# TensorE expert loop: order of the two halves in the second FFN product, and where the last-item flag is loaded

A Trainium2 kernel in raw Bass, reviewed for correctness before it was run.

## The reference

~~~python
import numpy as np
import jax
import jax.numpy as jnp
def _softmax(x, axis=-1):
    return jax.nn.softmax(x, axis=axis)
def _gelu(x):
    return jax.nn.gelu(x, approximate=True)
def _silu(x):
    return jax.nn.silu(x)
def _sigmoid(x):
    return jax.nn.sigmoid(x)
def _layernorm(x, axis=-1, eps=1e-05):
    m = jnp.mean(x, axis=axis, keepdims=True)
    v = jnp.var(x, axis=axis, keepdims=True)
    return (x - m) / jnp.sqrt(v + eps)
def _scatter_add(tgt, idx, src, axis=0):
    return tgt.at[idx].add(src)
def _segment_sum(src, seg, n):
    return jax.ops.segment_sum(src, seg, n)
kernel_name = 'mk_xattn_ffn_d1_seqx_r4_f427bd'
def setup_inputs(seed: int=0):
    np.random.seed(seed)
    _w = jnp.asarray
    def _rec_inputs():
        import jax
        import jax.numpy as jnp
        _rk = jax.random.key(seed)
        x = -0.0002928 + 1 * jax.random.normal(jax.random.fold_in(_rk, 1), (16, 128, 256), jnp.float32)
        _lenS = 128 - jax.random.randint(jax.random.fold_in(_rk, 7), (16,), 0, max(1, 128 // 4) + 1, jnp.int32)
        _lenS2 = 128 - jax.random.randint(jax.random.fold_in(_rk, 8), (16,), 0, max(1, 128 // 4) + 1, jnp.int32)
        _ctx_1024P = jax.random.normal(jax.random.fold_in(_rk, 11), (16, 16, 256), jnp.float32)
        _ctx_1024c = jax.random.dirichlet(jax.random.fold_in(_rk, 511), 0.3 * jnp.ones((16,), jnp.float32), (16, 128))
        _ctx_1024t = jnp.einsum('bsk,bkd->bsd', _ctx_1024c, _ctx_1024P)
        _ctx_1024t = _ctx_1024t * jax.lax.rsqrt(jnp.mean(jnp.square(_ctx_1024t)) + 1e-12) * 0.953939
        ctx_1024 = -1.39393e-06 + 0.999914 * (_ctx_1024t + 0.3 * jax.random.normal(jax.random.fold_in(_rk, 611), (16, 128, 256), jnp.float32))
        return (x, ctx_1024)
    x, ctx_1024 = _rec_inputs()
    def _L0_xattn_setup():
        import jax, jax.numpy as jnp
        import numpy as np
        EMBED = 256
        HEADS = 16
        HIDDEN = 256
        HEAD_DIM = EMBED // HEADS
        key = jax.random.key(seed)
        ks = jax.random.split(key, 9)
        s = 1.0 / np.sqrt(HIDDEN)
        return {'q': jax.random.normal(ks[0], (2, 512, HIDDEN), jnp.float32), 'k': jax.random.normal(ks[1], (2, 512, HIDDEN), jnp.float32), 'v': jax.random.normal(ks[2], (2, 512, HIDDEN), jnp.float32), 'wq': jax.random.normal(ks[3], (HIDDEN, EMBED), jnp.float32) * s, 'bq': jax.random.normal(ks[4], (EMBED,), jnp.float32) * s, 'wk': jax.random.normal(ks[5], (HIDDEN, EMBED), jnp.float32) * s, 'bk': jax.random.normal(ks[6], (EMBED,), jnp.float32) * s, 'wv': jax.random.normal(ks[7], (HIDDEN, EMBED), jnp.float32) * s, 'bv': jax.random.normal(ks[8], (EMBED,), jnp.float32) * s}
    _L0_xattn_all = _L0_xattn_setup()
    _L0_xattn_in = {k: v for k, v in _L0_xattn_all.items() if k in ('wq', 'bq', 'wk', 'bk', 'wv', 'bv')}
    del _L0_xattn_all
    def _L0_ffn_setup():
        import jax, jax.numpy as jnp
        import numpy as np
        N_EMBED = 256
        FFN_HIDDEN = 1024
        NUM_EXPERTS = 8
        TOP_K = 2
        key = jax.random.key(seed)
        ks = jax.random.split(key, 8)
        d, f, E = (N_EMBED, FFN_HIDDEN, NUM_EXPERTS)
        s_d = 1.0 / np.sqrt(d)
        s_f = 1.0 / np.sqrt(f)
        return {'x': jax.random.normal(ks[0], (2, 512, d), dtype=jnp.float32), 'Wg': jax.random.uniform(ks[1], (d, E), jnp.float32, -s_d, s_d), 'bg': jax.random.uniform(ks[2], (E,), jnp.float32, -s_d, s_d), 'W1': jax.random.uniform(ks[3], (E, d, f), jnp.float32, -s_d, s_d), 'b1': jax.random.uniform(ks[4], (E, f), jnp.float32, -s_d, s_d), 'W2': jax.random.uniform(ks[5], (E, f, d), jnp.float32, -s_f, s_f), 'b2': jax.random.uniform(ks[6], (E, d), jnp.float32, -s_f, s_f)}
    _L0_ffn_all = _L0_ffn_setup()
    _L0_ffn_in = {k: v for k, v in _L0_ffn_all.items() if k in ('Wg', 'bg', 'W1', 'b1', 'W2', 'b2')}
    del _L0_ffn_all
    return {'x': x, 'ctx_1024': ctx_1024, 'L0_xattn_wq': _L0_xattn_in['wq'], 'L0_xattn_bq': _L0_xattn_in['bq'], 'L0_xattn_wk': _L0_xattn_in['wk'], 'L0_xattn_bk': _L0_xattn_in['bk'], 'L0_xattn_wv': _L0_xattn_in['wv'], 'L0_xattn_bv': _L0_xattn_in['bv'], 'L0_ffn_Wg': _L0_ffn_in['Wg'], 'L0_ffn_bg': _L0_ffn_in['bg'], 'L0_ffn_W1': _L0_ffn_in['W1'], 'L0_ffn_b1': _L0_ffn_in['b1'], 'L0_ffn_W2': _L0_ffn_in['W2'], 'L0_ffn_b2': _L0_ffn_in['b2']}
def reference(x, ctx_1024, L0_xattn_wq, L0_xattn_bq, L0_xattn_wk, L0_xattn_bk, L0_xattn_wv, L0_xattn_bv, L0_ffn_Wg, L0_ffn_bg, L0_ffn_W1, L0_ffn_b1, L0_ffn_W2, L0_ffn_b2):
    import jax
    import jax.numpy as jnp
    def _L0_xattn_ref(q, k, v, wq, bq, wk, bk, wv, bv):
        import jax, jax.numpy as jnp
        import numpy as np
        EMBED = 256
        HEADS = 16
        HIDDEN = 256
        HEAD_DIM = EMBED // HEADS
        B = q.shape[0]
        def split_heads(x):
            return x.reshape(B, -1, HEADS, HEAD_DIM).transpose(0, 2, 1, 3)
        qh = split_heads(q @ wq + bq)
        kh = split_heads(k @ wk + bk)
        vh = split_heads(v @ wv + bv)
        scale = 1.0 / np.sqrt(HEAD_DIM).astype(np.float32)
        scores = jnp.einsum('bhqd,bhkd->bhqk', qh, kh) * scale
        probs = jax.nn.softmax(scores, axis=-1)
        out = jnp.einsum('bhqk,bhkd->bhqd', probs, vh)
        return out.transpose(0, 2, 1, 3).reshape(B, -1, EMBED)
    def _L0_ffn_ref(x, Wg, bg, W1, b1, W2, b2):
        import jax, jax.numpy as jnp
        import numpy as np
        N_EMBED = 256
        FFN_HIDDEN = 1024
        NUM_EXPERTS = 8
        TOP_K = 2
        gate_scores = jax.nn.softmax(x @ Wg + bg, axis=-1)
        topk_scores, topk_idx = jax.lax.top_k(gate_scores, TOP_K)
        topk_scores = topk_scores / (jnp.sum(topk_scores, axis=-1, keepdims=True) + 1e-08)
        onehot = jax.nn.one_hot(topk_idx, NUM_EXPERTS, dtype=x.dtype)
        combine_w = jnp.einsum('bsk,bske->bse', topk_scores, onehot)
        output = jnp.zeros_like(x)
        for e in range(NUM_EXPERTS):
            h = jax.nn.gelu(x @ W1[e] + b1[e])
            y = h @ W2[e] + b2[e]
            output = output + y * combine_w[..., e:e + 1]
        return output
    x = x + _L0_xattn_ref(_layernorm(x, axis=-1), ctx_1024, ctx_1024, L0_xattn_wq, L0_xattn_bq, L0_xattn_wk, L0_xattn_bk, L0_xattn_wv, L0_xattn_bv)
    x = x + _L0_ffn_ref(_layernorm(x, axis=-1), L0_ffn_Wg, L0_ffn_bg, L0_ffn_W1, L0_ffn_b1, L0_ffn_W2, L0_ffn_b2)
    return x
_drawn_inputs = setup_inputs
def setup_inputs(seed=0):
    import zlib
    import numpy as np
    out = dict(_drawn_inputs(seed))
    spreads = {}
    factors = {'L0_xattn_bq': 3.251, 'L0_xattn_bk': 8.0, 'L0_ffn_b1': 6.962, 'L0_ffn_b2': 4.934}
    for name, (base, spread) in spreads.items():
        noise = np.random.default_rng([zlib.crc32(name.encode()), seed]).standard_normal(out[name].shape)
        drawn = base * np.exp(spread * noise) if base else spread * noise
        out[name] = jnp.asarray(drawn.astype(out[name].dtype))
    for name, factor in factors.items():
        out[name] = (out[name] * factor).astype(out[name].dtype)
    return out
~~~

## The kernel before

This version passed the check below.

Parts that the change does not touch are left out, as marked.

~~~python
from contextlib import ExitStack
import concourse.bass as bass
from concourse import mybir
P = 128
ALU = mybir.AluOpType
ACT = mybir.ActivationFunctionType
AX_X = mybir.AxisListType.X
F32 = mybir.dt.float32
F32R = mybir.dt.float32r
F16 = mybir.dt.float16
BF16 = mybir.dt.bfloat16
I32 = mybir.dt.int32
def build_xattn_moe(nc, x, ctx_in, wq, bq, wk, bk, wv, bv, wg, bg, w1, b1, w2, b2, out):
    NB, S, D = x.shape
    NE, _, F = w1.shape
    HEADS = 16
    HD = D // HEADS
    DC = D // P
    FC = F // P
    HC = HEADS // DC
    GH = 4
    NG = HEADS // GH
    VW = 32
    U = 4
    NU = NB // U
    N = NB * S
    TPE = N // P
    ITEM = 2 * P
    ROW = D + NE
    SKIP = 2 * N
    SCALE = 1.0 / HD ** 0.5
    TOPK = 2
# ... lines 33 to 39 left out
    table = nc.dram_tensor("token_table", [N, ROW], F32).ap()
    table_v = table.rearrange("(b s) d -> b s d", s=S)
    with ExitStack() as stack:
        def sb(name, shape, dt=F32):
            return stack.enter_context(nc.sbuf_tensor(name, shape, dt))
        def sem(name):
            return stack.enter_context(nc.semaphore(name))
# ... lines 47 to 65 left out
        NBR = NE * FC + 2 * DC
# ... lines 67 to 132 left out
        items = sb("items", [P, NE], I32)
        more_items = sb("more_items", [P, NE], I32)
        tiles_of = sb("tiles_of", [P, NE], I32)
        last_full = sb("last_full", [P, NE], I32)
        w1_raw = [sb(f"w1_raw{i}", [P, DC, F]) for i in range(2)]
        w2_raw = [sb(f"w2_raw{i}", [P, FC, D]) for i in range(2)]
        w1_hi = [sb(f"w1_hi{i}", [P, DC, F], F32R) for i in range(2)]
        w2_hi = [sb(f"w2_hi{i}", [P, FC, D], F32R) for i in range(2)]
        w1_lo = [sb(f"w1_lo{i}", [P, DC, F], F32R) for i in range(2)]
        w2_lo = [sb(f"w2_lo{i}", [P, FC, D], F32R) for i in range(2)]
        get_idx = sb("get_idx", [P, 2], I32)
        put_new = sb("put_new", [P, 2], I32)
# ... lines 145 to 150 left out
        cw_now = sb("cw_now", [P, 2, NE])
        xT_hi = sb("xT_hi", [P, DC, ITEM], F32R)
        xT_lo = sb("xT_lo", [P, DC, ITEM], F32R)
        act_table = sb("act_table", [P, 1])
        bias_now = [sb(f"bias_now{i}", [P, FC]) for i in range(2)]
        h_chunk = sb("h_chunk", [P, 4, ITEM])
        assert FC * ITEM == DC * HC * P
        hT_hi, hT_lo = (k[:].rearrange("p c h n -> p (c h n)").rearrange("p (f n) -> p f n", f=FC)
                        for k in (kmask_hi, kmask_lo))
        yb = sb("yb", [P, 2, D])
# ... lines 161 to 163 left out
        ps = stack.enter_context(nc.psum_tensor("ps", [P, 8, 512], F32))
        PT, OB, MB = 4, 6, 7
        LG = D
        RK = LG + U * NE
        IDS = 512 - NE * TPE
# ... lines 169 to 237 left out
        h_sb = sem("hidden_pairs_split")
        y_ps = sem("y_in_psum")
        y_b = sem("y_biased")
        y_s = sem("y_scaled")
# ... lines 242 to 246 left out
        def wait_alone(eng, signal, value):
            if not isinstance(value, int):
                if eng.engine not in wait_registers:
                    wait_registers[eng.engine] = eng.alloc_register(f"wait_value_{len(wait_registers)}")
                eng.reg_mov(wait_registers[eng.engine], value)
                value = wait_registers[eng.engine]
            eng.wait_ge(consts, 1)
            eng.wait_ge(signal, value)
        def groups(eng, body):
            body(0, False)
            with eng.Fori(1, NU - 1) as q:
                body(q, False)
            body(NU - 1, True)
        @block.sync
        def _(sp):
# ... lines 262 to 273 left out
            def store_cw(q):
                sp.wait_ge(cw_s, q + 1)
                sp.dma_start(table_v[bass.ds(q * U, U), :, D:ROW].rearrange("b s e -> s b e"),
                             cw[:]).then_inc(cw_out, 16)
            def body(q, last):
                for u in range(U):
                    b = q * U + u
                    sp.wait_ge(x1_s, b + 1)
                    sp.dma_start(out_v[bass.ds(b, 1)].rearrange("o s d -> (o s) d"), x1[:]).then_inc(x1_out, 16)
                    sp.wait_ge(xn2_s, b + 1)
                    sp.dma_start(table_v[bass.ds(b, 1), :, 0:D].rearrange("o s d -> (o s) d"),
                                 xn2[:]).then_inc(xn2_out, 16)
                    if not (last and u >= U - 3):
                        sp.wait_ge(xcT_ps, b + 2)
                        sp.dma_start(ctx_sb[(u + 1) % 2][:], ctx_in[bass.ds(b + 3, 1)].rearrange("o s d -> (o s) d")
                                     ).then_inc(ctx_s[(u + 1) % 2], 16)
                    if u == 3 and not (isinstance(q, int) and q == 0):
# ... lines 291 to 296 left out
            sp.wait_ge(gat, 32)
            with sp.Fori(0, NE // 2 - 1) as pair:
                for par in range(2):
                    sp.wait_ge(lo1_done, pair * 2 + (par + 1))
                    sp.wait_ge(lo2_done, pair * 2 + (par + 1))
                    e = pair * 2 + (par + 2)
                    sp.dma_start(w1_raw[par][:], w1_v[bass.ds(e, 1)].rearrange("o p c f -> (o p) c f")
                                 ).then_inc(w_in[par], 16)
                    sp.dma_start(w2_raw[par][:], w2_v[bass.ds(e, 1)].rearrange("o p c d -> (o p) c d")
                                 ).then_inc(w_in[par], 16)
            sp.wait_ge(lists, 1)
            done = sp.alloc_register("sp_items_done")
            sp.reg_mov(done, 0)
            for e in range(NE):
                n = sp.value_load(items[0:1, e:e + 1], min_val=2, max_val=N // ITEM)
                sp.reg_add(done, done, n)
            total = sp.snap(done)
            wait_alone(sp, put_s, (total + 3) * 32)
        @block.tensor
        def _(pe):
            def rank_group(q):
                pe.wait_ge(pick_s, q + 1)
                rk = ps[:, PT + 1, RK:RK + U * NE]
                pk = picked[:].rearrange("p u e -> p (u e)")
                pe.matmul(rk, earlier[:], pk, start=True, stop=False)
                for d in range(1, U):
                    pe.matmul(rk[:, d * NE:], ones_bf[:], pk[:, :(U - d) * NE], start=False, stop=False)
                for u in range(U):
                    m = pe.matmul(rk[:, u * NE:(u + 1) * NE], ones_bf[:], run[:], start=False, stop=(u == U - 1))
                m.then_inc(rank_ps, 1)
            def place_ids(q):
                pe.wait_ge(hot_s_done, q + 1)
                for k in range(TOPK * U):
                    m = pe.matmul(ps[:, PT + 1, IDS:512], hot_s[:, k, :], hot_c[:, k, :],
                                  start=(k == 0), stop=(k == TOPK * U - 1))
                m.then_inc(ids_ps, 1)
# ... lines 333 to 362 left out
            def scores(b, banks=range(NG)):
                for g in banks:
                    c, first = g * DC // NG, g % (NG // DC) * GH
                    pe.wait_ge(kmask_s, b * DC + c + 1)
                    k_hi, k_lo = (k[:, c, first:first + GH, :] for k in (kmask_hi, kmask_lo))
                    pe.matmul(ps[:, g, :], qk_lo[:, c, :], k_hi, start=True, stop=False)
                    pe.matmul(ps[:, g, :], qk_hi[:, c, :], k_lo, start=False, stop=False)
                    pe.matmul(ps[:, g, :], qk_hi[:, c, :], k_hi, start=False, stop=True).then_inc(s_ps, 1)
            def logits(b, u):
                for c in range(DC):
                    m = pe.matmul(ps[:, PT + 1, LG + u * NE:LG + (u + 1) * NE], xn2T[:, c, :], wg_sb[:, c, :],
                                  start=(c == 0), stop=(c == DC - 1))
                m.then_inc(lg_ps, 1)
# ... lines 376 to 380 left out
            def turn_probs(b, g):
# ... lines 382 to 386 left out
                for i in range(GH):
                    m = pe.transpose(ps[:, PT + g % 2, i * P:(i + 1) * P], probs[:, g * GH + i, :], ident[:])
                m.then_inc(pT_ps, 1)
            def times_v(b, g, more1):
# ... lines 391 to 395 left out
                for i in range(GH):
                    m = pe.matmul(ps[i * VW:(i + 1) * VW, OB, g * P:(g + 1) * P],
                                  v_ext[:, g * GH + i, :], pT[:, g % 2, i, :], start=True, stop=True,
                                  tile_position=(0, i * VW))
                m.then_inc(pv_s, 1)
            def body(q, last):
                for u in range(U):
# ... lines 403 to 425 left out
                    for g in range(NG):
                        m = pe.transpose(ps[:, PT, g * P:(g + 1) * P], oT_sb[:, g, :], ident[:])
                    m.then_inc(o_ps, 1)
                    if more1:
                        scores(b + 1, [1])
                    if more2:
                        project_qk(b + 2)
                    if more1:
                        scores(b + 1, range(2, NG))
                    if last and u == U - 1:
                        place_ids(q)
                        pe.wait_ge(ids_s, NU)
                    pe.wait_ge(xn2_s, b + 1)
                    for c in range(DC):
                        m = pe.transpose(ps[:, PT + 1, c * P:(c + 1) * P], xn2[:, c * P:(c + 1) * P], ident[:])
                    m.then_inc(xn2T_ps, 1)
            pe.wait_ge(consts, 1)
            pe.wait_ge(small_in, 48)
            pe.transpose(ps[:, PT, 0:NBR], bias_rows[:], ident[0:NBR, 0:NBR]).then_inc(bias_ps, 1)
            turn_inputs(0, 0, 1)
            project_qk(0)
            project_v(0)
            turn_inputs(1, 1, 1)
            scores(0)
            project_qk(1)
            groups(pe, body)
            pe.wait_ge(xn2T_sb, NB)
            logits(NB - 1, U - 1)
            rank_group(NU - 1)
            pe.wait_ge(run_s, 1)
            pe.matmul(ps[:, PT, 0:NE], ones_bf[:], picks[:], start=True, stop=True).then_inc(cnt_ps, 1)
            place_ids(NU)
            g = pe.alloc_register("pe_item")
            pe.reg_mov(g, 1)
            chunks = pe.alloc_register("pe_chunks")
            pe.reg_mov(chunks, 0)
            pairs = pe.alloc_register("pe_pairs")
            pe.reg_mov(pairs, 0)
            def turn_item(k):
                pe.wait_ge(gat, k * 32)
                pe.wait_ge(xt_sb, k)
                for half in range(2):
                    for c in range(DC):
                        m = pe.transpose(ps[:, OB, c * ITEM + half * P:c * ITEM + (half + 1) * P],
                                         rows[half][:, c * P:(c + 1) * P], ident[:])
                m.then_inc(xt_ps, 1)
            flag = pe.alloc_register("pe_last_full")
            def first_product(par, k, hc):
                pe.wait_ge(xt_hi, k)
                for f in range(FC):
                    if f >= 4:
                        pe.wait_ge(h_act, hc + f - 3)
                    hidden = ps[:, f % 4, 0:ITEM]
                    w_hi, w_lo = (w[par][:, :, f * P:(f + 1) * P] for w in (w1_hi, w1_lo))
                    for c in range(DC):
                        pe.matmul(hidden, w_hi[:, c, :], xT_hi[:, c, :], start=(c == 0), stop=False)
                        pe.matmul(hidden, w_lo[:, c, :], xT_hi[:, c, :], start=False, stop=False)
                    if f == 0:
                        pe.wait_ge(xt_sb, k + 1)
                    for c in range(DC):
                        m = pe.matmul(hidden, w_hi[:, c, :], xT_lo[:, c, :], start=False, stop=(c == DC - 1))
                    m.then_inc(h_ps, 1)
            def second_product(par, half, hp):
                for f in range(FC):
                    if f % 2 == 0:
                        pe.wait_ge(h_sb, hp + f // 2 + 3)
                    y = ps[:, PT + half, 0:D]
                    h_hi_f, h_lo_f = (h[:, f, half * P:(half + 1) * P] for h in (hT_hi, hT_lo))
                    pe.matmul(y, h_lo_f, w2_hi[par][:, f, :], start=(f == 0), stop=False)
                    pe.matmul(y, h_hi_f, w2_lo[par][:, f, :], start=False, stop=False)
                    m = pe.matmul(y, h_hi_f, w2_hi[par][:, f, :], start=False, stop=(f == FC - 1))
                return m
            def item(pair, par, full=None):
                if full is not None:
                    pe.reg_mov(flag, full)
                k = pe.snap(g)
                hp = pe.snap(pairs)
                first_product(par, k, pe.snap(chunks))
                turn_item(k + 1)
                pe.wait_ge(lo2_done, pair * 2 + (par + 1))
                pe.wait_ge(y_s, k + 1)
                if full is None:
                    second_product(par, 1, hp)
                else:
                    with pe.If_ne(flag, 0):
                        second_product(par, 1, hp)
                second_product(par, 0, hp).then_inc(y_ps, 1)
                pe.reg_add(g, g, 1)
                pe.reg_add(chunks, chunks, FC)
                pe.reg_add(pairs, pairs, FC // 2)
            pe.wait_ge(lists, 1)
            turn_item(1)
            with pe.Fori(0, NE // 2) as pair:
                for par in range(2):
                    n = pe.value_load(more_items[0:1, bass.ds(pair * 2 + par, 1)], min_val=1,
                                      max_val=N // ITEM - 1)
                    wait_alone(pe, lo1_done, pair * 2 + (par + 1))
                    with pe.Fori(0, n) as _i:
                        item(pair, par)
                    full = pe.value_load(last_full[0:1, bass.ds(pair * 2 + par, 1)], min_val=0, max_val=1)
                    item(pair, par, full)
        @block.scalar
        def _(act):
            act.dma_start(bias_rows[0:NE * FC, :], b1.rearrange("e (f p) -> (e f) p", p=P)).then_inc(small_in, 16)
            act.dma_start(bias_rows[NE * FC:NE * FC + DC, :], bq.rearrange("(c p) -> c p", p=P)).then_inc(small_in, 16)
            act.dma_start(bias_rows[NE * FC + DC:NBR, :], bk.rearrange("(c p) -> c p", p=P)).then_inc(small_in, 16)
            act.dma_start(wv_sb[:], wv.rearrange("(c p) n -> p c n", p=P)).then_inc(wv_in, 16)
            act.dma_start(wg_sb[:], wg.rearrange("(c p) n -> p c n", p=P)).then_inc(wv_in, 16)
            act.dma_start(bv_bc[:], bv.partition_broadcast(P)).then_inc(bcast_in, 16)
            act.dma_start(bg_bc[:], bg.partition_broadcast(P)).then_inc(bcast_in, 16)
            def copy_xcT(b):
                act.wait_ge(xcT_ps, b + 1)
                act.copy(xcT[:], ps[:, MB, :].rearrange("p (j n) -> p j n", j=2 * DC)).then_inc(xcT_sb, 1)
            def round_weights(par, loads):
                act.wait_ge(w_in[par], loads)
                act.copy(w1_hi[par][:], w1_raw[par][:])
                act.copy(w2_hi[par][:], w2_raw[par][:]).then_inc(hi_done, 1)
            def router_exp(q):
                act.wait_ge(lg_s, q + 1)
                act.activation(ex[:], lgs[:], ACT.Exp).then_inc(ex_s, 1)
            def round_qk(b):
                act.wait_ge(qk_sb, b + 1)
                if not (isinstance(b, int) and b == 0):
                    act.wait_ge(kmask_s, b * DC)
                    act.wait_ge(s_ps, b * NG)
                act.copy(qk_hi[:], qkT[:]).then_inc(qk_hi_s, 1)
            def exp_probs(b, groups_of_heads=range(NG)):
                for g in groups_of_heads:
                    act.wait_ge(max_s, b * NG + g + 1)
                    for h in range(g * GH, (g + 1) * GH):
                        m = act.activation(probs[:, h, :], ps[:, g, (h % GH) * P:(h % GH + 1) * P], ACT.Exp,
                                           bias=negmax[:, h:h + 1])
                    m.then_inc(exp_s, 1)
            def body(q, last):
                for u in range(U):
                    b = q * U + u
                    for g in range(1, NG):
                        act.wait_ge(pT_ps, b * NG + g + 1)
                        if g >= 2:
                            act.wait_ge(pv_s, b * NG + g - 1)
                        act.copy(pT[:, g % 2, :, :], ps[:, PT + g % 2, :].rearrange("p (i n) -> p i n", i=GH)
                                 ).then_inc(pT_act, 1)
                    act.wait_ge(pv_s, (b + 1) * NG)
                    act.copy(oT_sb[:], ps[:, OB, :].rearrange("p (g n) -> p g n", g=NG)).then_inc(o_sb, 1)
                    if not (last and u >= U - 2):
                        copy_xcT(b + 2)
                    if not (last and u >= U - 1):
                        exp_probs(b + 1, range(NG // 2))
                    act.wait_ge(xn2T_ps, b + 1)
                    act.copy(xn2T[:], ps[:, PT + 1, 0:D].rearrange("p (c n) -> p c n", c=DC)).then_inc(xn2T_sb, 1)
                    if not (last and u >= U - 2):
                        round_qk(b + 2)
# ... lines 578 to 591 left out
            router_exp(NU - 1)
            g = act.alloc_register("act_chunks")
            act.reg_mov(g, 0)
            def gelu_item(par):
                k = act.snap(g)
                for f in range(FC):
                    act.wait_ge(h_ps, k + f + 1)
                    if f % 2 == 0:
                        act.wait_ge(h_sb, act.snap(p) + f // 2 + 1)
                    act.activation(h_chunk[:, f % 4, :], ps[:, f % 4, 0:ITEM], ACT.Gelu_apprx_tanh,
                                   bias=bias_now[par][:, f:f + 1]).then_inc(h_act, 1)
                act.reg_add(g, g, FC)
                act.reg_add(p, p, FC // 2)
            def expert(e, pair, par, last):
                n = act.value_load(more_items[0:1, bass.ds(e, 1)], min_val=1, max_val=N // ITEM - 1)
                act.wait_ge(bias_s, e + 1)
                gelu_item(par)
                if not last:
                    round_weights(1 - par, (pair + par + 1) * 32)
                with act.Fori(0, n) as _i:
                    gelu_item(par)
            p = act.alloc_register("act_pairs")
            act.reg_mov(p, 0)
            act.activation(act_table[:], head_mask[:, 0:1], ACT.Gelu_apprx_tanh)
            act.wait_ge(lists, 1)
            with act.Fori(0, NE // 2 - 1) as pair:
                for par in range(2):
                    expert(pair * 2 + par, pair, par, False)
            for par in range(2):
                expert(NE - 2 + par, NE // 2 - 1, par, par == 1)
        @block.vector
        def _(dve):
            ROUTE_STEPS = 31
            PER_GROUP = 4 * U + ROUTE_STEPS
            FIRST_GROUP = 4 * U + (NU - 2) * (2 * U + 1)
            step = [0]
            base = [0]
            def did(m):
                step[0] += 1
                m.then_inc(dve_step, 1)
            def settle(own=False):
                if own:
                    wait_alone(dve, dve_step, base[0] + step[0])
                else:
                    dve.wait_ge(dve_step, base[0] + step[0])
            def ln1_stats(first, end):
# ... lines 638 to 644 left out
                dve.tensor_scalar(vare[:, first:end], mv[:, first:end, 1:2].rearrange("p b o -> p (b o)"),
                                  1e-5, None, ALU.add).then_inc(stats_done, 1)
            def normalise(b):
                dve.wait_ge(rstd_done, b // U + 1 if isinstance(b, int) and b < 2 * U else NU)
                if isinstance(b, int) and b == 0:
                    pass
                else:
                    dve.wait_ge(xcT_ps, b)
                dve.tensor_scalar(xn[:], x_all[:, bass.ds(b, 1), :].rearrange("p o d -> p (o d)"),
                                  mean[:, bass.ds(b, 1)], rstd[:, bass.ds(b, 1)],
                                  ALU.subtract, ALU.mult).then_inc(xn_done, 1)
            def copy_qk(b):
# ... lines 657 to 659 left out
                dve.tensor_tensor(qkT[:], ps[:, OB, :].rearrange("p (j n) -> p j n", j=2 * DC),
                                  bias_cols[:, NE * FC:NBR].unsqueeze(2).to_broadcast([P, 2 * DC, P]),
                                  ALU.add).then_inc(qk_sb, 1)
            def split_qk(b):
# ... lines 664 to 673 left out
            def row_max(b, g):
# ... lines 675 to 677 left out
                dve.tensor_reduce(negmax[:, g * GH:(g + 1) * GH],
                                  ps[:, g, :].rearrange("p (h n) -> p h n", h=GH),
                                  AX_X, ALU.max, negate=True).then_inc(max_s, 1)
            def body(q, last):
                step[0] = 0
                base[0] = first_steps + (0 if isinstance(q, int) and q == 0 else
                                         q * PER_GROUP + FIRST_GROUP - PER_GROUP)
                for u in range(U):
# ... lines 686 to 692 left out
                    dve.wait_ge(pT_ps, b * NG + 1)
                    dve.tensor_copy(pT[:, 0, :, :], ps[:, PT, :].rearrange("p (i n) -> p i n", i=GH)
                                    ).then_inc(pT_dve, 1)
                    if more1:
# ... lines 697 to 708 left out
                    dve.wait_ge(o_ps, b + 1)
                    o_v = ps[:, PT, :].rearrange("p (h w) -> p h w", w=VW)
                    did(dve.reciprocal(inv_sum[:], o_v[:, :, HD:HD + 1].rearrange("p h o -> p (h o)")))
                    settle()
# ... lines 713 to 715 left out
                    if not (isinstance(q, int) and q == 0 and u == 0):
                        dve.wait_ge(x1_out, b * 16)
                    dve.tensor_tensor(x1[:], att[:], x_all[:, bass.ds(b, 1), :].rearrange("p o d -> p (o d)"),
                                      ALU.add).then_inc(x1_s, 1)
                    dve.wait_ge(x1_s, b + 1)
                    did(dve.bn_stats(stats2[:], x1[:]))
                    settle(own=True)
                    did(dve.bn_aggr(mv2[:], stats2[:]))
                    settle()
                    dve.tensor_scalar(vare2[:], mv2[:, 1:2], 1e-5, None, ALU.add).then_inc(var2_s, 1)
                    if more1:
                        row_max(b + 1, 1)
# ... lines 728 to 738 left out
            def read_logits(b, u):
                dve.wait_ge(lg_ps, b + 1)
                dve.tensor_tensor(lg[:, u, :], ps[:, PT + 1, LG + u * NE:LG + (u + 1) * NE], bg_bc[:], ALU.add
                                  ).then_inc(lg_read, 1)
            def bc(ap):
# ... lines 744 to 822 left out
            def route_ranks(q):
                dve.wait_ge(rank_ps, q + 2)
                rk = ps[:, PT + 1, RK:RK + U * NE].rearrange("p (u e) -> p u e", u=U)
                for k in range(TOPK):
                    m = dve.tensor_tensor(ohr[:, k], onehot[:, k], rk, ALU.mult)
# ... lines 828 to 841 left out
            def route_split():
                did(dve.tensor_scalar(tile_i[:], rank_i[:], 7, None, ALU.arith_shift_right))
                did(dve.tensor_scalar(slot_i[:], rank_i[:], P - 1, None, ALU.bitwise_and))
                settle()
            def route_columns():
# ... lines 847 to 860 left out
            def one_hots(q, k, first, end):
                for u in range(first, end):
                    dve.tensor_scalar(hot_s[:, k * U + u, :], iota_s[:], slot_f[:, k, u:u + 1], None, ALU.is_equal)
                    m = dve.tensor_scalar(hot_c[:, k * U + u, :], iota_c[:], col_f[:, k, u:u + 1],
                                          tok1[:, bass.ds(q * U + u, 1)], ALU.is_equal, ALU.mult)
                return m
            def route_add(q):
                dve.wait_ge(ids_ps, q + 1)
                if not (isinstance(q, int) and q == 0):
                    dve.wait_ge(ids_s, q)
                dve.tensor_tensor(ids[:], ids[:], ps[:, PT + 1, IDS:512], ALU.add).then_inc(ids_s, 1)
            did(dve.memset(v_ext[:], 0.0))
            dve.memset(picks[:], 0.0).then_inc(rank_ps, 1)
# ... lines 874 to 884 left out
            dve.wait_ge(bias_ps, 1)
            did(dve.tensor_copy(bias_cols[:], ps[:, PT, 0:NBR]))
            dve.wait_ge(consts, 1)
            settle()
# ... lines 889 to 923 left out
            settle()
            did(dve.tensor_scalar(tile_i[:], rank_i[:], 7, None, ALU.arith_shift_right))
            did(dve.tensor_scalar(slot_i[:], rank_i[:], P - 1, None, ALU.bitwise_and))
            route_weights(last)
            route_columns()
# ... lines 929 to 931 left out
            dve.wait_ge(cnt_ps, 1)
            did(dve.tensor_scalar(cnt_f[:], ps[:, PT, 0:NE], float(P - 1), None, ALU.add))
            settle()
            did(dve.tensor_copy(cnt_i[:], cnt_f[:]))
            settle()
            did(dve.tensor_scalar(tiles_of[:], cnt_i[:], P.bit_length() - 1, None, ALU.arith_shift_right))
            settle()
            did(dve.tensor_scalar(tiles_f[:], tiles_of[:], 1.0, None, ALU.add))
            settle()
            did(dve.tensor_copy(cnt_i[:], tiles_f[:]))
            settle()
            did(dve.tensor_scalar(cnt_i[:], cnt_i[:], 1, None, ALU.arith_shift_right))
            settle()
            did(dve.tensor_scalar(items[:], cnt_i[:], 2.0, None, ALU.max))
            did(dve.tensor_scalar(more_items[:], cnt_i[:], 2.0, -1.0, ALU.max, ALU.add))
            settle()
            did(dve.scalar_tensor_tensor(last_full[:], items[:], 2.0, tiles_of[:], ALU.mult, ALU.is_equal))
            route_add(NU)
            dve.wait_ge(ids_s, NU + 1)
# ... lines 951 to 954 left out
            dve.scalar_tensor_tensor(ids_put[:], ids[:], -1.0, ids_f[:], ALU.add, ALU.add).then_inc(lists, 1)
            g = dve.alloc_register("dve_item")
            dve.reg_mov(g, 1)
            pairs = dve.alloc_register("dve_pairs")
            dve.reg_mov(pairs, 0)
            def take_item(k):
                dve.wait_ge(xt_ps, k)
                turned = ps[:, OB, :].rearrange("p (c n) -> p c n", c=DC)
                dve.tensor_copy(xT_hi[:], turned).then_inc(xt_hi, 1)
                for half in range(2):
                    dve.tensor_copy(cw_next[:, half, :], rows[half][:, D:ROW])
                dve.wait_ge(xt_hi, k)
                dve.tensor_tensor(xT_lo[:], turned, xT_hi[:].bitcast(F32), ALU.subtract).then_inc(xt_sb, 1)
            dve.wait_ge(lists, 1)
            take_item(1)
            def item(e):
                k = dve.snap(g)
                hp = dve.snap(pairs)
                dve.wait_ge(xt_sb, k + 1)
                dve.wait_ge(y_s, k + 1)
                dve.tensor_copy(cw_now[:], cw_next[:]).then_inc(cw_moved, 1)
                for j in range(FC // 2):
                    two = slice(j * 2, j * 2 + 2)
                    raw = h_chunk[:, j % 2 * 2:j % 2 * 2 + 2, :]
                    dve.wait_ge(h_act, (hp + j) * 2 + 2)
                    dve.tensor_copy(hT_hi[:, two, :], raw).then_inc(h_hi, 1)
                    dve.wait_ge(h_hi, hp + j + 1)
                    dve.tensor_tensor(hT_lo[:, two, :], raw, hT_hi[:, two, :].bitcast(F32), ALU.subtract
                                      ).then_inc(h_sb, 1)
                dve.wait_ge(cw_moved, k)
                take_item(k + 1)
                dve.wait_ge(y_ps, k)
                for half in range(2):
                    m = dve.tensor_tensor(yb[:, half, :], ps[:, PT + half, 0:D],
                                          b2_bc[:, bass.ds(e, 1), :].rearrange("p o d -> p (o d)"), ALU.add)
                m.then_inc(y_b, 1)
                dve.wait_ge(y_b, k)
                dve.wait_ge(put_s, (k + 2) * 32)
                for half in range(2):
                    m = dve.tensor_scalar(yw[half][:], yb[:, half, :],
                                          cw_now[:, half, bass.ds(e, 1)], None, ALU.mult)
                m.then_inc(y_s, 1)
                dve.reg_add(g, g, 1)
                dve.reg_add(pairs, pairs, FC // 2)
            def take_bias(e, par):
                dve.tensor_copy(bias_now[par][:], bias_cols[:, bass.ds(e * FC, FC)]).then_inc(bias_s, 1)
            def expert(e, par, first=False, last=False):
                n = dve.value_load(items[0:1, bass.ds(e, 1)], min_val=2, max_val=N // ITEM)
                if not last:
                    take_bias(e + 1, 1 - par)
                if not first:
                    dve.wait_ge(hi_done, e + 1)
                    dve.tensor_tensor(w2_lo[par][:], w2_raw[par][:], w2_hi[par][:].bitcast(F32), ALU.subtract
                                      ).then_inc(lo2_done, 1)
                with dve.Fori(0, n) as _i:
                    item(e)
            take_bias(0, 0)
            dve.wait_ge(b2_in, 16)
            expert(0, 0, first=True)
            with dve.Fori(0, NE // 2 - 1) as pair:
                expert(pair * 2 + 1, 1)
                expert(pair * 2 + 2, 0)
            expert(NE - 1, 1, last=True)
        @block.gpsimd
        def _(pool):
# ... lines 1020 to 1042 left out
            settle()
            did(pool.tensor_scalar(iota_c[:], iota_s[:], -float(NE * TPE), None, ALU.add))
            did(pool.affine_select(out=head_mask[:], in_=head_mask[:], compare_op=ALU.is_ge, fill=0.0, base=HD - 1,
                                   pattern=[[HD, HC]], channel_multiplier=-1))
# ... lines 1047 to 1072 left out
            def add_rows():
                for half in range(2):
                    pool.indirect_dma_start(out_rows, bass.IndirectOffsetOnAxis(put_idx[:, half:half + 1], 0),
                                            yw[half][:], None, bounds_check=N - 1, oob_is_err=False,
                                            compute_op=ALU.add).then_inc(put_s, 16)
            for rows_of in (put_idx, put_next, put_new):
# ... lines 1079 to 1094 left out
            w1_low_part(0, 0)
            pool.tensor_tensor(w2_lo[0][:], w2_raw[0][:], w2_hi[0][:].bitcast(F32), ALU.subtract
                               ).then_inc(lo2_done, 1)
            pool.wait_ge(gets_listed, 1)
            pool.wait_ge(xn2_out, NB * 16)
            pool.wait_ge(cw_out, (NU + 1) * 16)
            pool.wait_ge(x1_out, NB * 16)
            g = pool.alloc_register("pool_item")
            pool.reg_mov(g, 1)
            def get_rows():
                for half in range(2):
                    pool.indirect_dma_start(rows[half][:], None, table,
                                            bass.IndirectOffsetOnAxis(get_idx[:, half:half + 1], 0)
                                            ).then_inc(gat, 16)
            def put_rows(k, col):
# ... lines 1110 to 1114 left out
                wait_alone(pool, put_q, k * 3 + 2)
                pool.tensor_copy(put_new[:], ids_put[:, bass.ds(col, 2)]).then_inc(put_q, 1)
                wait_alone(pool, y_s, k)
                add_rows()
            def next_rows(k, col):
                wait_alone(pool, xt_sb, k)
                pool.tensor_copy(get_idx[:], ids_get[:, bass.ds(col, 2)]).then_inc(idx_s, 1)
                wait_alone(pool, idx_s, k)
                get_rows()
            def item(e, i, par=None, fetched=False):
                k = pool.snap(g)
                col = e * TPE + i * 2
                if not fetched:
                    next_rows(k, col)
                put_rows(k, col)
                if par is not None:
                    w1_low_part(par, e)
                pool.reg_add(g, g, 1)
            def expert(e, par, fetched=False):
                m = pool.value_load(more_items[0:1, bass.ds(e, 1)], min_val=1, max_val=N // ITEM - 1)
                item(e, 0, par, fetched)
                with pool.Fori(0, m) as i:
                    item(e, i + 1)
            next_rows(1, 0)
            pool.wait_ge(lists, 1)
            expert(0, None, fetched=True)
            with pool.Fori(0, NE // 2 - 1) as pair:
                expert(pair * 2 + 1, 1)
                expert(pair * 2 + 2, 0)
            expert(NE - 1, 1)
            k = pool.snap(g)
            wait_alone(pool, xt_sb, k)
# ... lines 1147 to 1150 left out
_INS = ["x", "ctx_1024", "L0_xattn_wq", "L0_xattn_bq", "L0_xattn_wk", "L0_xattn_bk", "L0_xattn_wv", "L0_xattn_bv",
        "L0_ffn_Wg", "L0_ffn_bg", "L0_ffn_W1", "L0_ffn_b1", "L0_ffn_W2", "L0_ffn_b2"]
def kernel(**inputs):
# ... lines 1154 to 1156 left out
    from concourse.bass_utils import run_bass_kernel_spmd as _run
    nc = _bacc.Bacc("TRN2", target_bir_lowering=False, num_devices=1)
    arrays, args = {}, []
    for name in _INS:
        a = _np.ascontiguousarray(inputs[name])
        arrays[f"in_{name}"] = a
        args.append(nc.dram_tensor(f"in_{name}", a.shape, _mybir.dt.from_np(a.dtype), kind="ExternalInput").ap())
    shape = arrays["in_x"].shape
    args.append(nc.dram_tensor("out_0", shape, _mybir.dt.float32, kind="ExternalOutput").ap())
# ... lines 1166 to 1169 left out
~~~

## The change

For every item but an expert's last, the second product now walks the hidden chunks once and feeds both 128-row halves at each chunk, instead of running half 1 completely and then half 0. Both halves can then start as soon as VectorE has split the first pair of chunks. The last item keeps the conditional skip of half 1. Its flag is read into a register at the start of the expert, next to the trip count, so no load sits between the loop and the last item.

~~~diff
--- before.py
+++ after.py
@@ -468,9 +468,9 @@
                     for c in range(DC):
                         m = pe.transpose(ps[:, OB, c * ITEM + half * P:c * ITEM + (half + 1) * P],
                                          rows[half][:, c * P:(c + 1) * P], ident[:])
                 m.then_inc(xt_ps, 1)
-            flag = pe.alloc_register("pe_last_full")
+            second_half = pe.alloc_register("pe_second_half")
             def first_product(par, k, hc):
                 pe.wait_ge(xt_hi, k)
                 for f in range(FC):
                     if f >= 4:
@@ -484,47 +484,46 @@
                         pe.wait_ge(xt_sb, k + 1)
                     for c in range(DC):
                         m = pe.matmul(hidden, w_hi[:, c, :], xT_lo[:, c, :], start=False, stop=(c == DC - 1))
                     m.then_inc(h_ps, 1)
-            def second_product(par, half, hp):
+            def second_product(par, halves, hp):
                 for f in range(FC):
                     if f % 2 == 0:
                         pe.wait_ge(h_sb, hp + f // 2 + 3)
-                    y = ps[:, PT + half, 0:D]
-                    h_hi_f, h_lo_f = (h[:, f, half * P:(half + 1) * P] for h in (hT_hi, hT_lo))
-                    pe.matmul(y, h_lo_f, w2_hi[par][:, f, :], start=(f == 0), stop=False)
-                    pe.matmul(y, h_hi_f, w2_lo[par][:, f, :], start=False, stop=False)
-                    m = pe.matmul(y, h_hi_f, w2_hi[par][:, f, :], start=False, stop=(f == FC - 1))
+                    for half in halves:
+                        y = ps[:, PT + half, 0:D]
+                        h_hi_f, h_lo_f = (h[:, f, half * P:(half + 1) * P] for h in (hT_hi, hT_lo))
+                        pe.matmul(y, h_lo_f, w2_hi[par][:, f, :], start=(f == 0), stop=False)
+                        pe.matmul(y, h_hi_f, w2_lo[par][:, f, :], start=False, stop=False)
+                        m = pe.matmul(y, h_hi_f, w2_hi[par][:, f, :], start=False, stop=(f == FC - 1))
                 return m
-            def item(pair, par, full=None):
-                if full is not None:
-                    pe.reg_mov(flag, full)
+            def item(pair, par, last):
                 k = pe.snap(g)
                 hp = pe.snap(pairs)
                 first_product(par, k, pe.snap(chunks))
                 turn_item(k + 1)
                 pe.wait_ge(lo2_done, pair * 2 + (par + 1))
                 pe.wait_ge(y_s, k + 1)
-                if full is None:
-                    second_product(par, 1, hp)
+                if last:
+                    with pe.If_ne(second_half, 0):
+                        second_product(par, [1], hp)
+                    second_product(par, [0], hp).then_inc(y_ps, 1)
                 else:
-                    with pe.If_ne(flag, 0):
-                        second_product(par, 1, hp)
-                second_product(par, 0, hp).then_inc(y_ps, 1)
+                    second_product(par, [0, 1], hp).then_inc(y_ps, 1)
                 pe.reg_add(g, g, 1)
                 pe.reg_add(chunks, chunks, FC)
                 pe.reg_add(pairs, pairs, FC // 2)
             pe.wait_ge(lists, 1)
             turn_item(1)
             with pe.Fori(0, NE // 2) as pair:
                 for par in range(2):
-                    n = pe.value_load(more_items[0:1, bass.ds(pair * 2 + par, 1)], min_val=1,
-                                      max_val=N // ITEM - 1)
+                    expert = bass.ds(pair * 2 + par, 1)
+                    n = pe.value_load(more_items[0:1, expert], min_val=1, max_val=N // ITEM - 1)
+                    pe.reg_mov(second_half, pe.value_load(last_full[0:1, expert], min_val=0, max_val=1))
                     wait_alone(pe, lo1_done, pair * 2 + (par + 1))
                     with pe.Fori(0, n) as _i:
-                        item(pair, par)
-                    full = pe.value_load(last_full[0:1, bass.ds(pair * 2 + par, 1)], min_val=0, max_val=1)
-                    item(pair, par, full)
+                        item(pair, par, False)
+                    item(pair, par, True)
         @block.scalar
         def _(act):
             act.dma_start(bias_rows[0:NE * FC, :], b1.rearrange("e (f p) -> (e f) p", p=P)).then_inc(small_in, 16)
             act.dma_start(bias_rows[NE * FC:NE * FC + DC, :], bq.rearrange("(c p) -> c p", p=P)).then_inc(small_in, 16)
~~~

## The check

The check is the build for the chip, then a run in the instruction-level simulator with its race detector on. The run must end, and the outputs must be finite and agree with the reference within bounds. The ways it can end:

A. it passes
B. a data race: two accesses to the same memory (SBUF, PSUM or DRAM) that nothing orders, a PSUM bank conflict among them
C. a semaphore race: a wait that different increments can meet, or an increment or clear that is not ordered with a wait and can change what the wait sees
D. deadlock or hang: instructions wait on each other for ever, whether the build finds the cycle, the simulator stops, or the run times out
E. NaN or inf turns up in an output or on the way
F. wrong values: finite, but they differ from the reference by more than the check allows
G. a read of memory that was never written or still holds another tile's data, or an access out of bounds
H. the build refuses the kernel: no space, an operand or instruction that the hardware rules do not allow, or a check of the builder such as low-precision accumulation
I. the chip stops the program with an error

## The review, before the run

**PSUM accumulation.** In `second_product(par, [0, 1], hp)` two groups are open together. Half 0 goes to `ps[:, PT, 0:D]` (bank 4) and half 1 to `ps[:, PT + 1, 0:D]` (bank 5). Per the Trainium skill's PSUM page, a start clears written-bits only in its own 2 KiB bank, so neither group can clear the other's. Each bank still gets one `start` at f=0 and one `stop` at f=7. The order of its 24 matmuls is unchanged, so the sums are the same.

**y_ps.** The returned `m` is now f=7 of half 1 for ordinary items and f=7 of half 0 for the last. Each is the last matmul issued in its item. Matmuls complete in program order (the skill's TensorE page), so the one increment covers both banks, as before. There is one increment per item on either path, which matches `dve.wait_ge(y_ps, k)`.

**Reuse of banks 4 and 5.** `pe.wait_ge(y_s, k + 1)` still precedes both paths. With y_s starting two ahead, as the other waits imply, it means VectorE has finished item k-1, including its reads for `yb`. Meanwhile ScalarE reads banks 0–3 and `take_item` reads bank 6, so no bank is shared.

**hT_hi / hT_lo.** Pair j is written before h_sb reaches hp+j+3, given the two-pair start that `gelu_item` also assumes. The wait stands before both halves at f=0, 2, 4, 6, giving hp+3 to hp+6. Dropping the second pass of waits loses nothing. VectorE overwrites hT for the next item only after `dve.wait_ge(y_ps, k)`, which follows both halves.

**Deadlock.** `first_product` and `turn_item(k + 1)` still come before the second product. Every h_sb value needs only TensorE increments already issued and work on the other engines that does not wait for y_ps of this item. No new dependency appears.

**The moved flag load.** This deserves the least trust. `last_full` was first read after at least one full item; now it is read before the first. VectorE writes it, then runs `route_add(NU)`, waits on ids_s, and increments `lists` on a later instruction. TensorE has passed `pe.wait_ge(lists, 1)`. A later increment on VectorE covers earlier writes elsewhere in the passing code: `cw_next` is covered by the xt_sb increment on `xT_lo`. Nothing shown writes `last_full` again, so the early read is ordered and sees the final value.

**Register life.** `second_half` is its own `alloc_register`, written once per (pair, par), and must survive `Fori(0, n)`. Nothing in `item(pair, par, False)` writes it. `g`, `chunks` and `pairs` survive the same loops, and the old `flag` fed `If_ne` the same way. `n` remains the result of a separate `value_load`. Reusing the slice object `expert` yields the same index expression twice.

**Trip counts.** n is `more_items`, at least 1, plus one last item: `items` in total. VectorE runs `items` trips; ScalarE and Pool run 1 + `more_items`. Advances of g, chunks and pairs are unchanged.

**Skipped half.** When the flag is 0, bank 5 keeps the previous item's finite y. The expert's earlier item always writes it, since n ≥ 1. VectorE reads it exactly as in the passing version, so there is no new uninitialised read.

**Build.** No operand shape or dtype changes. The waits ahead of the first matmul are still lo2_done, y_s and h_sb. `wait_alone(pe, lo1_done, ...)` still stands directly before the loop. All callers of `item` and `second_product` shown use the new signatures.

Chances: A 93%, B 2%, C 1%, D 1%, E 0.5%, F 1%, G 0.5%, H 1%, I 0%.

Forecast: A

## The result

The version passed the check.

## Why

Only one engine's code changed, so the question is what TensorE's new order does to the waits around it. The passing run found no fault in that order on the inputs it used. The reasons below are read from the code, because no run with a part left out is shown.

**Two groups open at once.** In the new loop, half 0 opens its group at f=0, half 1 opens its own next, and both stay open until f=7. `y = ps[:, PT + half, 0:D]` puts them in banks 4 and 5, so each `start=(f == 0)` acts on its own bank. Each half is only 256 fp32 columns, so both would have fitted in one 512-column bank. Placed that way, half 1's start would have cleared half 0's written-bits. On the chip, by the skill's PSUM page, half 0's next matmul would then have overwritten its partial sum, giving finite wrong values (not run).

**The single increment.** `m` is the last matmul issued. That is half 1 at f=7 for `[0, 1]`, and half 0 at f=7 for the last item. TensorE completes matmuls in order, so `y_ps` covers both banks. Had the increment sat on half 0's f=7 matmul in the merged loop, VectorE could have read bank 5 while half 1's last three matmuls were still due (not run). On the last item the increment stays outside `pe.If_ne(second_half, 0)`. Inside it, a flag of 0 would have left `dve.wait_ge(y_ps, k)` one short for ever (not run).

**hT.** The merged loop waits `hp + f // 2 + 3` before either half uses a pair: hp+3, hp+4, hp+5, hp+6. `second_product` waits `h_sb` for hp+6 at f=6 and VectorE splits only four pairs per item, so the count must start at 2 or more. With a start of 2, pair j is complete at hp+j+3. The old second pass repeated waits already met. VectorE rewrites hT for the next item only after `dve.wait_ge(y_ps, k)`, which follows both halves, as it did before.

**Banks 4 and 5 between items.** `pe.wait_ge(y_s, k + 1)` stands before both branches. The start value of `y_s` lies in lines left out. Item 1's wait for 2 on both engines implies a start of at least 2. With a start of 2, k+1 means item k-1 is scaled. Its PSUM reads came before that.

**The earlier flag load.** `last_full` is written once in the shown code. `route_add(NU)`, `dve.wait_ge(ids_s, NU + 1)` and the instruction that increments `lists` come after it on VectorE. TensorE passes `pe.wait_ge(lists, 1)` before any expert. Loading the flag above that wait would have been an unordered read (not run).

**The register.** `second_half` is set once per expert, and nothing in `item(pair, par, False)` writes it. It therefore still holds this expert's flag when the last item runs. The trip counts are unchanged: n loop trips plus one, which equals `items`.

**A skipped half.** With the flag 0, VectorE still reads bank 5. Since `more_items` is at least 1, an earlier item of the same expert has written both banks, so the values are finite.

**What the evidence does not settle.** The row counts per expert are not shown. 4096 assignments over 8 experts average 512 rows, or 4 tiles, but nothing shows that both flag values occurred. No timing is given, so any gain from the new order is not run.

## On a chip

The Trainium skill's PSUM page says that two engines on one bank and quadrant at the same time raise an error on the chip; by the code, the `y_s` and `y_ps` waits keep TensorE and VectorE apart on banks 4 and 5 within the expert loop. Nothing shown tells whether the output stays within bounds on silicon or whether the interleaving saves time there.

## The review in hindsight

The forecast was right. The step that decided it was checking, for each wait, that it still covers both halves: `h_sb` ahead of each pair, `y_s` ahead of both branches, and `y_ps` on the last matmul issued in either path. Putting the two open groups in banks 4 and 5 closed the main numerical risk.

The review rightly trusted the moved flag load least, and closed it with the order of VectorE's writes before `lists`.

There is one real gap. It did not check reuse of the weight buffers across experts, although the second product that reads them was reordered. The shown code closes this. ScalarE's `round_weights(1 - par, ...)` runs after `gelu_item(par)` for the new expert's first item, which waits for that item's `h_ps`. TensorE issues those matmuls after the previous expert's last second product. VectorE rewrites `w2_lo` only after its items have waited for their `y_ps`.

## What to carry to other kernels

When two accumulation loops are merged into one, check that the groups now open together, if each begins with its own start, lie in different PSUM banks or quadrants, and that the completion increment sits on the last matmul issued in every branch. Check also that each wait of both old passes still stands ahead of every use it guarded. When a load of a runtime flag moves earlier, find the semaphore that orders it after the flag's write, and confirm that nothing rewrites its register before the branch.
